# A change to a kernel

A Trainium2 kernel in raw Bass. Each change is traced through the code before it is run; then its result is given, and at the end why.

## The inputs

The reference program's inputs, by name, type and shape:

~~~text
x: float32 [16, 256, 128]
ctx_1024: float32 [16, 1601, 128]
L0_attn_Wqk: float32 [128, 256]
L0_attn_bqk: float32 [256]
L0_attn_Wv: float32 [128, 128]
L0_attn_bv: float32 [128]
L0_attn_Wn: float32 [128, 16]
L0_attn_bn: float32 [16]
L0_attn_Wo: float32 [128, 128]
L0_attn_bo: float32 [128]
L0_xattn_Wq: float32 [128, 128]
L0_xattn_Wk: float32 [128, 128]
L0_xattn_Wv: float32 [128, 128]
L0_xattn_Wo: float32 [128, 128]
L0_ffn_wqkv: float32 [2, 128, 1536]
L0_ffn_q_scale: float32 [2, 64]
L0_ffn_k_scale: float32 [2, 64]
L0_ffn_wo: float32 [2, 512, 128]
L0_ffn_ln_g: float32 [2, 128]
L0_ffn_ln_b: float32 [2, 128]
L0_ffn_w1: float32 [2, 128, 682]
L0_ffn_b1: float32 [2, 682]
L0_ffn_w2: float32 [2, 341, 128]
L0_ffn_b2: float32 [2, 128]
~~~

## The kernel

This version passes the check below. Parts that the changes do not touch are left out, as marked.

~~~python
from contextlib import ExitStack
import concourse.bass as bass
from concourse import mybir
from concourse.bass import ds
F32 = mybir.dt.float32
BF16 = mybir.dt.bfloat16
I32 = mybir.dt.int32
ALU = mybir.AluOpType
ACT = mybir.ActivationFunctionType
AX = mybir.AxisListType
P = 128
B, S, D = 16, 256, 128
T = B * S
H, HD = 16, 8
HG, HL = 4, 4
PARTS = 3
COMBOS = PARTS * PARTS
ROWS = COMBOS * HD
PAIR_DMAS = 2 * COMBOS
CTX = 1601
ST = (CTX + P - 1) // P
CTXP = ST * P
KCH = CTXP // HG
VCH = [(0, 4), (4, 7), (7, 10), (10, 13)]
CH = 512
NCH = T // CH
FH, FD = 8, 64
# ... lines 28 to 33 left out
class Own:
    def __init__(self, eng, sem, per):
        self.eng, self.sem, self.per, self.base, self.n = eng, sem, per, 0, 0
    def turn(self, i):
        assert self.n in (0, self.per), (self.n, self.per)
        self.base, self.n = i * self.per, 0
# ... lines 40 to 43 left out
    def wait(self, n=None):
        self.eng.wait_ge(self.sem, self.base + (self.n if n is None else n))
def layer_norm(nc, tag, norms, src, dst, loads=(), zeros=(), gain=None, source=None,
# ... lines 47 to 51 left out
    with ExitStack() as ctx:
        sb = lambda name, shape, dt: ctx.enter_context(nc.sbuf_tensor(f"{tag}_{name}", shape, dt))
        ps = lambda name, shape: ctx.enter_context(nc.psum_tensor(f"{tag}_{name}", shape, F32))
        sem = lambda name: ctx.enter_context(nc.semaphore(f"{tag}_{name}"))
# ... lines 56 to 62 left out
        at = [slice(n * CH, (n + 1) * CH) for n in range(NCH)]
# ... lines 64 to 67 left out
        block = ctx.enter_context(nc.Block())
        if loads or source is not None:
            @block.sync
            def _(sp):
                if source is not None:
                    for n in range(NCH):
                        sp.dma_start(src[:, at[n]], source[:, at[n]]).then_inc(arrived[n], 16)
                for tile, dram in loads:
                    sp.dma_start(tile, dram).then_inc(landed, 16)
                if loads:
                    sp.wait_ge(landed, 16 * len(loads))
        if zeros:
            @block.gpsimd
            def _(pool):
                for n, ap in enumerate(zeros):
                    pool.memset(ap, 0.0).then_inc(cleared, 1)
                    pool.wait_ge(cleared, n + 1)
# ... lines 85 to 126 left out
        def _(dve):
            def refine(g):
                done = (run * NG + g) * 3
# ... lines 130 to 183 left out
def retention_project(nc, zT, w, qp, kp, vtok, q9, k9, packed):
    with ExitStack() as ctx:
        sb = lambda name, shape, dt=F32: ctx.enter_context(nc.sbuf_tensor(f"r_{name}", shape, dt))
        ps = lambda name, shape: ctx.enter_context(nc.psum_tensor(f"r_{name}", shape, F32))
        sem = lambda name: ctx.enter_context(nc.semaphore(f"r_{name}"))
# ... lines 189 to 192 left out
        psq = [ps(f"psq{u}", [P, CH]) for u in range(2)]
        psk = [ps(f"psk{u}", [P, CH]) for u in range(2)]
        psn = [ps(f"psn{u}", [P, CH]) for u in range(2)]
        psv = [ps(f"psv{u}", [P, CH]) for u in range(2)]
        h_ready, projected, neg_bn = sem("h_ready"), sem("projected"), sem("neg_bn")
        n_exp, k_ready, hi_ready, mid_ready = sem("n_exp"), sem("k_ready"), sem("hi_ready"), sem("mid_ready")
        q_ready, v_ready, rest, last = sem("q_ready"), sem("v_ready"), sem("rest"), sem("last")
        nbn = sb("nbn", [P, 1])
        block = ctx.enter_context(nc.Block())
# ... lines 202 to 209 left out
        def _(sp):
            for m in range(2):
                sp.wait_ge(last, 2 * m + 2)
                stack_pair(sp, m, qp, kp, q9[m], k9[m], packed[m])
            for m in range(2):
                sp.wait_ge(packed[m], PAIR_DMAS * 16)
        @block.tensor
        def _(pe):
            def chunk(n, u):
                pe.wait_ge(h_ready, n + 1)
                if not isinstance(n, int):
                    pe.wait_ge(k_ready, n - 1)
                    pe.wait_ge(v_ready, n - 1)
                pe.matmul(psn[u][:, :], w["wn"][:, :], hc[u][:, :], start=True, stop=True)
                pe.matmul(psq[u][:, :], w["wq"][:, :], hc[u][:, :], start=True, stop=True)
                pe.matmul(psk[u][:, :], w["wk"][:, :], hc[u][:, :], start=True, stop=True)
                for t in range(CH // P):
                    ins = pe.matmul(psv[u][:, t * P:(t + 1) * P], hc[u][:, t * P:(t + 1) * P],
                                    w["wv"][:, :], start=True, stop=True)
                ins.then_inc(projected, 1)
            chunks(pe, chunk)
        @block.gpsimd
        def _(pool):
            def chunk(n, u):
                if not isinstance(n, int):
                    pool.wait_ge(projected, n - 1)
                pool.tensor_copy(hc[u][:, :], zT[:, ds(n * CH, CH)]).then_inc(h_ready, 1)
            chunks(pool, chunk)
# ... lines 238 to 257 left out
        def _(dve):
            with dve.Fori(0, NCH // 2) as i:
                for u in range(2):
# ... lines 261 to 263 left out
                    dve.scalar_tensor_tensor(q32[u][:, :], psq[u][:, :], w["bq"][:, 0:1], inv_n[u][:, :],
                                             ALU.add, ALU.mult).then_inc(q_ready, 1)
                    dve.tensor_tensor(vtok[:, ds(n * (CH // P), CH // P), :],
                                      psv[u][:, :].rearrange("p (t n) -> p t n", n=P),
                                      w["bv"][:, :].unsqueeze(1).broadcast_to([P, CH // P, P]),
                                      ALU.add).then_inc(v_ready, 1)
                    for m, (x, parts) in enumerate(((k32[u], kp), (q32[u], qp))):
                        dve.wait_ge(hi_ready, 2 * n + m + 1)
                        dve.tensor_tensor(x[:, :], x[:, :], parts[:, 0, at], ALU.subtract).then_inc(rest, 1)
                    for m, (x, parts) in enumerate(((k32[u], kp), (q32[u], qp))):
                        dve.wait_ge(mid_ready, 2 * n + m + 1)
                        dve.tensor_tensor(parts[:, 2, at], x[:, :], parts[:, 1, at], ALU.subtract).then_inc(last, 1)
def retention(nc, xT, w, qp, kp, vtok, causal, q9, k9, vb, packed):
    with ExitStack() as ctx:
        sb = lambda name, shape, dt=F32: ctx.enter_context(nc.sbuf_tensor(f"a_{name}", shape, dt))
        ps = lambda name, shape: ctx.enter_context(nc.psum_tensor(f"a_{name}", shape, F32))
        sem = lambda name: ctx.enter_context(nc.semaphore(f"a_{name}"))
        m0 = [sb(f"m0{r}", [P, HL, S]) for r in range(2)]
        m1 = [sb(f"m1{r}", [P, HL, P]) for r in range(2)]
        oT = [sb(f"oT{u}", [P, S]) for u in range(2)]
# ... lines 284 to 291 left out
        mixed, o_ready, out_ready, added = sem("mixed"), sem("o_ready"), sem("out_ready"), sem("added")
        block = ctx.enter_context(nc.Block())
# ... lines 294 to 301 left out
        def _(sp):
            with sp.Fori(0, B // 4 - 1) as i:
                for w2 in range(2):
                    sp.wait_ge(score1, (2 * i + w2 + 1) * 2 * HG)
                    stack_pair(sp, 2 * i + w2 + 2, qp, kp, q9[w2], k9[w2], packed[w2])
        @block.gpsimd
        def _(pool):
            def turn(n, w4):
                if not isinstance(n, int) or n >= 2:
                    pool.wait_ge(mixed, (n - 1) * HG)
                for g in range(HG):
                    lo = g * HL * HD
                    ins = pool.tensor_copy(vb[w4 % 2][:, :, g, :, HD * g:HD * (g + 1)],
                                           vtok[:, ds(2 * n, 2), lo:lo + HL * HD].rearrange("p t (h d) -> p t h d", h=HL))
                ins.then_inc(v_ready, 1)
            turns(pool, turn)
        @block.tensor
        def _(pe):
            def project_out(n, u):
                pe.wait_ge(o_ready, n + 1)
                pe.matmul(psy[:, 0:S], w["wo"][:, :], oT[u][:, :], start=True, stop=True).then_inc(out_ready, 1)
            def turn(n, w4):
# ... lines 324 to 336 left out
                def mix(g):
                    c = n * HG + g
                    if g == 0:
                        pe.wait_ge(v_ready, n + 1)
                    pe.wait_ge(masked0, c + 1)
                    pe.wait_ge(copied, c + 1)
                    for h in range(HL):
                        pe.matmul(pso[32 * h:32 * h + 32, u * S:(u + 1) * S], vb[u][:, 0, g, h, :], m0[g % 2][:, h, :],
                                  start=(g == 0), stop=False)
                    pe.wait_ge(masked1, c + 1)
                    for h in range(HL):
                        ins = pe.matmul(pso[32 * h:32 * h + 32, u * S + P:(u + 1) * S], vb[u][:, 1, g, h, :],
                                        m1[g % 2][:, h, :], start=False, stop=(g == HG - 1))
                    ins.then_inc(mixed, 1)
# ... lines 351 to 364 left out
        def _(dve):
            def add(n):
                dve.wait_ge(out_ready, n + 1)
                at = ds(n * S, S)
                dve.scalar_tensor_tensor(xT[:, at], psy[:, 0:S], w["bo"][:, 0:1], xT[:, at],
                                         ALU.add, ALU.add).then_inc(added, 1)
            def turn(n, w4):
                for g in range(HG):
                    c = n * HG + g
                    dve.wait_ge(score0, c + 1)
                    dve.tensor_tensor(m0[g % 2][:, :, 0:P], ps0[g % 2][:, :, :], diagonal,
                                      ALU.mult).then_inc(masked0, 1)
                    dve.wait_ge(score1, c + 1)
                    dve.tensor_tensor(m1[g % 2][:, :, :], ps1[g % 2][:, :, :], diagonal,
                                      ALU.mult).then_inc(masked1, 1)
                    if g == 1 and (not isinstance(n, int) or n > 0):
                        add(n - 1)
            turns(dve, turn)
            add(B - 1)
        @block.scalar
        def _(act):
            def turn(n, w4):
                u = w4 % 2
                for g in range(HG):
                    c = n * HG + g
                    act.wait_ge(score_full, c + 1)
                    act.activation(m0[g % 2][:, :, P:S], ps_full[g % 2][:, :, :], ACT.Copy).then_inc(copied, 1)
# ... lines 392 to 660 stand in the diff
    UNIT = [(0, (0, 1, 2, 3)), (0, (4, 5, 6, 7)), (1, (0, 1)), (1, (2, 3)), (1, (4, 5)), (1, (6, 7))]
    KEYS = [(0, P), (WINDOW, S)]
    NEWTON = 12
    QK = 2 * FH
    with ExitStack() as ctx:
        sb = lambda name, shape, dt=F32: ctx.enter_context(nc.sbuf_tensor(f"{tag}_{name}", shape, dt))
        ps = lambda name, shape: ctx.enter_context(nc.psum_tensor(f"{tag}_{name}", shape, F32))
        sem = lambda name: ctx.enter_context(nc.semaphore(f"{tag}_{name}"))
        hs, qz, prob = cleared
        tabA, tabB = sb("tabA", [P, 2, 2, FD]), sb("tabB", [P, 2, 2, FD])
# ... lines 671 to 682 left out
        oT = sb("oT", [P, FH // 2, S])
# ... lines 684 to 687 left out
        pss = [ps(f"pss{r}", [P, CH]) for r in range(2)]
        pso = ps("pso", [P, FH // 2, S])
        ready, shifted, qk_projected, squared = sem("ready"), sem("shifted"), sem("qk_projected"), sem("squared")
        v_projected, v_ready, summed, raw_ready = sem("v_projected"), sem("v_ready"), sem("summed"), sem("raw_ready")
        straight, halved = sem("straight"), sem("halved")
        joined, newton, scaled = sem("joined"), sem("newton"), [sem(f"scaled{t}") for t in range(2)]
        flipped, placed, scored, masked = sem("flipped"), sem("placed"), sem("scored"), sem("masked")
        negated, exped, inverted, normed = sem("negated"), sem("exped"), sem("inverted"), sem("normed")
        turned, copied, valued, o_ready = sem("turned"), sem("copied"), sem("valued"), sem("o_ready")
        placed_k, out_ready, added = sem("placed_k"), sem("out_ready"), sem("added")
        block = ctx.enter_context(nc.Block())
        def exists(n):
            return not isinstance(n, int) or 0 <= n < B
        def at_least(eng, sem, value):
            if not isinstance(value, int) or value > 0:
                eng.wait_ge(sem, value)
# ... lines 704 to 728 left out
        def _(pool):
# ... lines 730 to 736 left out
            def join(n, u, t):
                if exists(n):
                    pool.wait_ge(halved, (2 * n + t) * 2 + 2)
                    pool.wait_ge(straight, 2 * n + t + 1)
                    pool.tensor_tensor(direct[u][t][:, :, :], direct[u][t][:, :, :], turned_half[t][:, :, :],
                                       ALU.add).then_inc(joined, 1)
# ... lines 743 to 749 left out
            def turn(n, u):
                for s in range(NSU):
                    if s == 3:
                        turn_halves(n + 2, 0)
                        join(n + 2, u, 0)
                        turn_halves(n + 2, 1)
                    if s == 4:
                        join(n + 2, u, 1)
                        scale_keys(n + 2, u, 0)
                        scale_keys(n + 2, u, 1)
            pool.wait_ge(ready, 2)
            turns(pool, turn)
        @block.tensor
        def _(pe):
# ... lines 764 to 775 left out
            def project_v(n, u, t):
                if exists(n):
# ... lines 778 to 781 left out
                    pe.matmul(psvy[:, :], hs[u][:, t * P:(t + 1) * P], w["wqkv"][:, 2 * INNER:3 * INNER],
                              start=True, stop=True).then_inc(v_projected, 1)
# ... lines 784 to 794 left out
            def score(n, u, s):
                if exists(n):
                    blk, heads = UNIT[s]
                    nh, lo, hi = keys_of(s)
                    if s == 0:
                        pe.wait_ge(placed, 4 * n + 4)
                        pe.wait_ge(placed_k, 2 * n + 2)
                    at_least(pe, masked, n * NSU + s - 1)
                    for m, h in enumerate(heads):
                        ins = pe.matmul(scores_of(pss[s % 2], s)[:, m, :], qz[u][:, h, blk * P:(blk + 1) * P],
                                        kT[u][:, h // 2, lo:hi], start=True, stop=True)
                    ins.then_inc(scored, 1)
# ... lines 807 to 835 left out
            def turn(n, u):
# ... lines 837 to 856 left out
        def _(dve):
# ... lines 858 to 926 left out
            def add(n):
# ... lines 928 to 931 left out
            def turn(n, u):
# ... lines 933 to 965 left out
        def _(act):
# ... lines 967 to 980 left out
            def place(n, u, t):
# ... lines 982 to 986 left out
                for e in range(2):
                    rows = slice(64 * e, 64 * e + 64)
# ... lines 989 to 1008 left out
            def turn(n, u):
# ... lines 1010 to 1029 left out
def gated_unit(nc, tag, zT, hs, w, xT=None, out=None):
    with ExitStack() as ctx:
        sb = lambda name, shape, dt=F32: ctx.enter_context(nc.sbuf_tensor(f"{tag}_{name}", shape, dt))
        ps = lambda name, shape: ctx.enter_context(nc.psum_tensor(f"{tag}_{name}", shape, F32))
        sem = lambda name: ctx.enter_context(nc.semaphore(f"{tag}_{name}"))
# ... lines 1035 to 1040 left out
        down, added = sem("down"), sem("added")
        summed, stored = (sem("summed"), sem("stored")) if out is not None else (None, None)
        block = ctx.enter_context(nc.Block())
        if out is not None:
            @block.sync
            def _(sp):
                for n in range(NCH):
                    sp.wait_ge(summed, n + 1)
                    sp.dma_start(out[:, n * CH:(n + 1) * CH], xT[:, n * CH:(n + 1) * CH]).then_inc(stored, 16)
                sp.wait_ge(stored, 16 * NCH)
# ... lines 1051 to 1057 left out
        def _(pe):
# ... lines 1059 to 1067 left out
            def narrow(n, u):
                pe.wait_ge(gate_ready, HC * (n + 1))
                if not isinstance(n, int) or n > 0:
                    pe.wait_ge(added, n)
# ... lines 1072 to 1084 left out
        def _(act):
            with act.Fori(0, NCH) as n:
                for c in range(HC):
                    act.wait_ge(up, HC * n + c + 1)
                    act.activation(gelu[c][:, :], psg[c][:, :], ACT.Gelu,
                                   bias=w["b1"][:, HC + c:HC + c + 1]).then_inc(gelu_ready, 1)
        @block.vector
        def _(dve):
            def add(n):
                dve.wait_ge(down, n + 1)
                at = ds(n * CH, CH)
                dve.scalar_tensor_tensor(zT[:, at], psy[:, :], w["b2"][:, 0:1], zT[:, at],
                                         ALU.add, ALU.add).then_inc(added, 1)
                if out is not None:
                    dve.wait_ge(added, n + 1)
                    dve.tensor_tensor(xT[:, at], xT[:, at], zT[:, at], ALU.add).then_inc(summed, 1)
            def shift_by_bias(n):
                at = ds(n * CH, CH)
                dve.tensor_scalar(hs[:, at], hs[:, at], w["ln_b"][:, 0:1], None, ALU.add).then_inc(affine, 1)
            def chunk(n, u):
                for c in range(HC):
                    dve.wait_ge(gelu_ready, HC * n + c + 1)
                    dve.scalar_tensor_tensor(gated[u][c][:, :], psa[c][:, :], w["b1"][:, c:c + 1], gelu[c][:, :],
                                             ALU.add, ALU.mult).then_inc(gate_ready, 1)
# ... lines 1109 to 1115 left out
def build(nc, a, out):
    with ExitStack() as ctx:
        sb = lambda name, shape, dt=F32: ctx.enter_context(nc.sbuf_tensor(name, shape, dt))
        xT = sb("xT", [P, T])
        zT = sb("zT", [P, T])
# ... lines 1121 to 1123 left out
        norms = {"ones_mean": ones_mean, "eps": eps, "pick": pick, "runs": 0, "sems": [
            ctx.enter_context(nc.semaphore(f"norm_{n}")) for n in (
                "mean_ready", "centered", "square_ready", "var_ready", "log_ready", "guess_ready", "newton",
                "spread", "normed")]}
        made = ctx.enter_context(nc.semaphore("made"))
        with nc.Block() as block:
            @block.vector
            def _(dve):
                dve.memset(pick[:, :], 0.0).then_inc(made, 1)
                dve.wait_ge(made, 1)
                for c in range(4):
                    dve.memset(pick[32 * c:32 * c + 1, :], 1.0).then_inc(made, 1)
                dve.memset(ones_mean[:, :], 1.0 / D)
                dve.memset(eps[:, :], 1e-5).then_inc(made, 1)
                dve.wait_ge(made, 6)
        with ExitStack() as c1:
            w, loads = tiles_for(nc, c1, "w1", {
# ... lines 1141 to 1144 left out
            s1 = lambda name, shape, dt=F32: c1.enter_context(nc.sbuf_tensor(name, shape, dt))
            q9, k9 = ([s1(f"{x}9{m}", [P, H, 2 * S], BF16) for m in range(2)] for x in "qk")
            vb = [s1(f"vb{u}", [P, 2, HG, HL, 32]) for u in range(2)]
            layer_norm(nc, "n1", norms, xT, zT, loads,
                       [x[64:P, :, :].bitcast(F32) for x in (*q9, *k9)] + [x[:, :, :, :, :] for x in vb],
                       source=a["x"])
            qp, kp = s1("qp", [P, PARTS, T], BF16), s1("kp", [P, PARTS, T], BF16)
            vtok = s1("vtok", [P, T // P, D])
            packed = [c1.enter_context(nc.semaphore(f"packed{m}")) for m in range(2)]
            retention_project(nc, zT, w, qp, kp, vtok, q9, k9, packed)
            retention(nc, xT, w, qp, kp, vtok, w["causal"], q9, k9, vb, packed)
        with ExitStack() as c2:
            w, loads = tiles_for(nc, c2, "w2", {
# ... lines 1158 to 1174 stand in the diff
                w, more = tiles_for(nc, c3, f"w3{l}", {
                    "wqkv": (a["f_wqkv"][l], [P, 3 * INNER]), "wo": (a["f_wo"][l], [P, FH // 2, D]),
                    "cosine": (a["cosine"], [P, 2, 2, FD]), "sine": (a["sine"], [P, 2, 2, FD]),
                    "scales": (a["f_scales"][l], [P, 2, FD]), "scales_turned": (a["f_scales_turned"][l], [P, 2, FD]),
                    "window": (a["window"], [P, 2, S]), "identity": (a["identity"], [P, P]),
                    "ln_g": (a["f_ln_g"][l], [P, 1]), "ln_b": (a["f_ln_b"][l], [P, 1]),
                    "w1": (a["f_w1"][l], [P, 2 * HC * P]), "b1": (a["f_b1"][l], [P, 2 * HC]),
                    "w2": (a["f_w2"][l], [P, HC, D]), "b2": (a["f_b2"][l], [P, 1])})
                ws.append(w)
                loads += more
# ... lines 1185 to 1197 left out
                    gated_unit(nc, f"g{l}", zT, hs, w, xT, out)
def tiles_for(nc, ctx, tag, table):
    tiles = {k: ctx.enter_context(nc.sbuf_tensor(f"{tag}_{k}", shape, F32)) for k, (_, shape) in table.items()}
    return tiles, [(tiles[k][tuple(slice(None) for _ in shape)], dram) for k, (dram, shape) in table.items()]
def layouts(x, ctx_1024, L0_attn_Wqk, L0_attn_bqk, L0_attn_Wv, L0_attn_bv, L0_attn_Wn, L0_attn_bn, L0_attn_Wo,
            L0_attn_bo, L0_xattn_Wq, L0_xattn_Wk, L0_xattn_Wv, L0_xattn_Wo, L0_ffn_wqkv, L0_ffn_q_scale,
            L0_ffn_k_scale, L0_ffn_wo, L0_ffn_ln_g, L0_ffn_ln_b, L0_ffn_w1, L0_ffn_b1, L0_ffn_w2, L0_ffn_b2):
    import numpy as np
    f = lambda v: np.ascontiguousarray(np.asarray(v), dtype=np.float32)
    col = lambda v: f(v).reshape(-1, 1)
# ... lines 1208 to 1214 stand in the diff
    hmaj = np.array([h for d in range(HD) for h in range(H)])
    wqk, bqk = np.asarray(L0_attn_Wqk), np.asarray(L0_attn_bqk)
    def spread(wo):
        return f(np.asarray(wo).reshape(HG, HL, HD, D).transpose(1, 0, 2, 3).reshape(H * HD, D))
    w1 = np.zeros((DEPTH, D, 2, HC * P), np.float32)
    w1[..., 0:HID] = np.asarray(L0_ffn_w1).reshape(DEPTH, D, 2, HID)
    b1 = np.zeros((DEPTH, 2, HC * P), np.float32)
    b1[..., 0:HID] = np.asarray(L0_ffn_b1).reshape(DEPTH, 2, HID)
    w2 = np.zeros((DEPTH, HC * P, D), np.float32)
    w2[:, 0:HID] = np.asarray(L0_ffn_w2)
    qk_scales = np.stack([np.asarray(L0_ffn_q_scale), np.asarray(L0_ffn_k_scale)], 1)
    both = lambda g: f(np.broadcast_to(g(qk_scales)[:, None], (DEPTH, P, 2, FD)))
    half = np.arange(0, FD, 2, dtype=np.float32)
# ... lines 1228 to 1234 left out
    sine = np.stack([-by_scale(sin), by_scale(sin)], 2)
    tiles = lambda v: f(v.reshape(2, P, 2, FD).transpose(1, 0, 2, 3))
    cosine, sine = tiles(cosine), tiles(sine)
    window = np.full((P, 2, S), NEG, np.float32)
    for blk in range(2):
        i = blk * P + s
        window[:, blk][(t <= i) & (t >= i - WINDOW)] = 0.0
    return {
        "x": f(np.asarray(x).reshape(T, D).T),
        "r_wq": f(wqk[:, 0:D][:, dmaj]), "r_wk": f(wqk[:, D:][:, dmaj]), "r_wn": f(np.asarray(L0_attn_Wn)[:, hmaj]),
# ... lines 1245 to 1251 stand in the diff
        "f_scales": both(lambda v: v), "f_scales_turned": both(lambda v: np.roll(v, FD // 2, axis=-1)),
        "f_ln_g": f(L0_ffn_ln_g)[:, :, None], "f_ln_b": f(L0_ffn_ln_b)[:, :, None],
        "f_w1": w1.reshape(DEPTH, D, 2 * HC * P), "f_b1": f(b1.reshape(DEPTH, 2 * HC, P).transpose(0, 2, 1)),
        "f_w2": f(w2.reshape(DEPTH, HC, P, D).transpose(0, 2, 1, 3)), "f_b2": f(L0_ffn_b2)[:, :, None],
        "cosine": cosine, "sine": sine, "window": window, "identity": np.eye(P, dtype=np.float32),
        "causal": (s <= t).astype(np.float32),
    }
def kernel(**inputs):
    import numpy as _np
    import concourse.bacc as _bacc
# ... lines 1262 to 1272 left out
~~~

## The check

Each version is built for the chip and then run in the instruction-level simulator with its race detector on. The run must end, and the outputs must be finite and agree with the reference within bounds. A version can fail by a data race, a semaphore race, a deadlock, NaN or inf, wrong values, a read of memory that it has not written, or a refusal by the build. The simulator fills memory that was never written with NaN and refuses most reads of bytes that still belong to an earlier tile.

## Change 1, to the kernel above

~~~diff
--- before.py
+++ after.py
@@ -392,269 +392,241 @@
                 act.wait_ge(mixed, (n + 1) * HG)
                 act.activation(oT[u][:, :], pso[:, u * S:(u + 1) * S], ACT.Copy).then_inc(o_ready, 1)
             turns(act, turn)
-def stack_half(sp, e, tiles, queries, keys, stacked):
-    for a in range(PARTS):
-        for b in range(PARTS):
-            r = (a * PARTS + b) * HD
-            sp.dma_start(tiles["qx"][e][r:r + HD, :, :], tiles["qp"][64 * e:64 * e + 64, a, queries]).then_inc(stacked, 16)
-            sp.dma_start(tiles["kx"][e][r:r + HD, :, :], tiles["kp"][64 * e:64 * e + 64, b, :]).then_inc(stacked, 16)
-def cross_start(nc, zT, w, tiles):
-    with ExitStack() as ctx:
-        sb = lambda name, shape, dt=F32: ctx.enter_context(nc.sbuf_tensor(f"xq_{name}", shape, dt))
-        ps = lambda name, shape: ctx.enter_context(nc.psum_tensor(f"xq_{name}", shape, F32))
-        sem = lambda name: ctx.enter_context(nc.semaphore(f"xq_{name}"))
-        qp, kp, cT, vnext = tiles["qp"], tiles["kp"], tiles["cT"], tiles["vnext"]
-        rest = [sb(f"rest{u}", [P, CH]) for u in range(4)]
-        psq = [ps(f"psq{u}", [P, CH]) for u in range(4)]
-        psv = [ps(f"psv{c}", [P, CH]) for c in range(4)]
-        projected, hi_ready, rest_ready = sem("projected"), sem("hi_ready"), sem("rest_ready")
-        mid_ready, lo_ready, stacked = sem("mid_ready"), sem("lo_ready"), sem("stacked")
-        v_projected, v_copied = sem("v_projected"), sem("v_copied")
-        block = ctx.enter_context(nc.Block())
-        def groups(eng, body):
-            body(0, KCH, kp, lambda u: slice(u * KCH, (u + 1) * KCH))
-            with eng.Fori(1, NCH // 4 + 1) as i:
-                body(i, CH, qp, lambda u: ds((4 * (i - 1) + u) * CH, CH))
-        @block.sync
-        def _(sp):
-            kx, qx = tiles["kx"][0], tiles["qx"][0]
-            for b, ready in enumerate((hi_ready, mid_ready, lo_ready)):
-                sp.wait_ge(ready, 4)
-                for a in range(PARTS):
-                    r = (a * PARTS + b) * HD
-                    sp.dma_start(kx[r:r + HD, :, :], kp[0:64, b, :]).then_inc(stacked, 16)
-            for a, ready in enumerate((hi_ready, mid_ready, lo_ready)):
-                sp.wait_ge(ready, 5)
-                for b in range(PARTS):
-                    r = (a * PARTS + b) * HD
-                    sp.dma_start(qx[r:r + HD, :, :], qp[0:64, a, 0:S]).then_inc(stacked, 16)
-            sp.wait_ge(stacked, 2 * COMBOS * 16)
-        @block.tensor
-        def _(pe):
-            for c in range(4):
-                pe.matmul(psq[c][:, 0:KCH], w["wk"][:, :], cT[:, c * KCH:(c + 1) * KCH],
-                          start=True, stop=True).then_inc(projected, 1)
-            with pe.Fori(1, NCH // 4 + 1) as i:
-                for u in range(4):
-                    pe.wait_ge(rest_ready, 4 * (i - 1) + u + 1)
-                    pe.matmul(psq[u][:, :], w["wq"][:, :], zT[:, ds((4 * (i - 1) + u) * CH, CH)],
-                              start=True, stop=True).then_inc(projected, 1)
-            for c, (a, b) in enumerate(VCH):
-                for j in range(a, b):
-                    ins = pe.matmul(psv[c][:, (j - a) * P:(j - a + 1) * P], cT[:, j * P:(j + 1) * P],
-                                    w["wv"][:, :], start=True, stop=True)
-                ins.then_inc(v_projected, 1)
-        @block.scalar
-        def _(act):
-            def group(i, width, parts, at):
-                for u in range(4):
-                    act.wait_ge(projected, 4 * i + u + 1)
-                    act.activation(parts[:, 0, at(u)], psq[u][:, 0:width], ACT.Copy).then_inc(hi_ready, 1)
-                for u in range(4):
-                    act.wait_ge(rest_ready, 4 * i + u + 1)
-                    act.activation(parts[:, 1, at(u)], rest[u][:, 0:width], ACT.Copy).then_inc(mid_ready, 1)
-            groups(act, group)
-            for c, (a, b) in enumerate(VCH):
-                act.wait_ge(v_projected, c + 1)
-                act.activation(vnext[:, a:b, :], psv[c][:, 0:(b - a) * P].rearrange("p (t n) -> p t n", n=P),
-                               ACT.Copy).then_inc(v_copied, 1)
-        @block.vector
-        def _(dve):
-            def group(i, width, parts, at):
-                for u in range(4):
-                    dve.wait_ge(hi_ready, 4 * i + u + 1)
-                    if not isinstance(i, int):
-                        dve.wait_ge(lo_ready, 4 * (i - 1) + u + 1)
-                    dve.tensor_tensor(rest[u][:, 0:width], psq[u][:, 0:width], parts[:, 0, at(u)],
-                                      ALU.subtract).then_inc(rest_ready, 1)
-                for u in range(4):
-                    dve.wait_ge(mid_ready, 4 * i + u + 1)
-                    dve.tensor_tensor(parts[:, 2, at(u)], rest[u][:, 0:width], parts[:, 1, at(u)],
-                                      ALU.subtract).then_inc(lo_ready, 1)
-            groups(dve, group)
-def cross_attention(nc, xT, w, tiles, context):
+def cross_attention(nc, zT, xT, w, tiles, context):
+    PAIRS = HG * ST // 2
     UNITS = HG * ST
-    NSTACK = 2 * COMBOS * 16
-    K_AT = {9: 0, 16: 1, 22: 2, 29: 3}
-    V_AT = {32: 0, 35: 1, 42: 2, 45: 3}
-    WO_AT = 3
-    NP = 4
+    PACKED = 2 * PARTS * HL * 16
+    SLOT = [p % 3 for p in range(18)] + [0, 1, 2, 3, 0, 1, 2, 3]
+    O_AT, K_AT, Q_AT, V_AT = 2, {4: 0, 6: 1, 8: 2, 10: 3}, 12, {14: 0, 16: 1, 18: 2, 20: 3}
+    assert len(SLOT) == PAIRS
     with ExitStack() as ctx:
         sb = lambda name, shape, dt=F32: ctx.enter_context(nc.sbuf_tensor(f"x_{name}", shape, dt))
         ps = lambda name, shape: ctx.enter_context(nc.psum_tensor(f"x_{name}", shape, F32))
         sem = lambda name: ctx.enter_context(nc.semaphore(f"x_{name}"))
-        cT, kx, qx, kp, vnext = (tiles[k] for k in ("cT", "kx", "qx", "kp", "vnext"))
-        krest = sb("krest", [P, KCH])
-        v = tiles["v"]
-        probs = [sb(f"probs{r}", [P, HL, S]) for r in range(NP)]
+        cT, v = tiles["cT"], tiles["v"]
+        kp, krest = sb("kp", [P, PARTS, CTXP], BF16), sb("krest", [P, KCH])
+        qp, qrest = sb("qp", [P, PARTS, S], BF16), sb("qrest", [P, S])
+        kx = [sb(f"kx{u}", [P, HG, CTXP], BF16) for u in range(2)]
+        qx = [sb(f"qx{u}", [P, HG, PARTS * S], BF16) for u in range(2)]
+        vnext = sb("vnext", [P, ST, D])
+        probs = [[sb(f"probs{s}{y}", [P, 2, 2, S]) for y in range(2)] for s in range(4)]
         oT = sb("oT", [P, S])
-        pss = [ps(f"pss{r}", [P, HL, S]) for r in range(2)]
-        acc = [ps(f"acc{r}", [P, CH]) for r in range(2)]
-        psk = ps("psk", [P, CH])
-        psv = ps("psv", [P, CH])
-        c_landed, stacked = sem("c_landed"), [sem(f"stacked{e}") for e in range(2)]
-        k_projected, k_cut, v_projected, v_copied, v_set = (
-            sem("k_projected"), sem("k_cut"), sem("v_projected"), sem("v_copied"), sem("v_set"))
+        pss = [ps(f"pss{b}", [P, 2, 2, S]) for b in range(3)]
+        acc = ps("acc", [P, CH])
+        psp = ps("psp", [P, CH])
+        c_landed = [sem(f"c_landed{u}") for u in range(2)]
+        stacked = [sem(f"stacked{u}") for u in range(2)]
+        projected, freed = sem("projected"), sem("freed")
+        k_cut, q_cut, v_set, v_copied = sem("k_cut"), sem("q_cut"), sem("v_set"), sem("v_copied")
         scored, weighed, mixed, o_ready = sem("scored"), sem("weighed"), sem("mixed"), sem("o_ready")
-        out_ready, added = sem("out_ready"), sem("added")
         block = ctx.enter_context(nc.Block())
+        def o_use(n):
+            return 10 * n + 18
+        def k_use(m, c):
+            return 10 * m - 1 + c if not isinstance(m, int) or m else c
+        def q_use(m):
+            return 10 * m + 3 if not isinstance(m, int) or m else 4
+        def v_use(m, c):
+            return 10 * m + 4 + c if not isinstance(m, int) or m else 5 + c
         def turns(eng, body):
-            body(0, 0)
+            body(0, 0, 0)
             with eng.Fori(0, B // 2 - 1) as i:
-                body(2 * i + 1, 1)
-                body(2 * i + 2, 0)
-            body(B - 1, 1, last=True)
+                body(2 * i + 1, 1, i)
+                body(2 * i + 2, 0, i + 1)
+            body(B - 1, 1, B // 2 - 1, last=True)
         @block.sync
         def _(sp):
-            def load(n):
-                sp.dma_start(cT[:, :], context[ds(n, 1), :, :].rearrange("a p s -> (a p) s")).then_inc(c_landed, 16)
-            def stack(n, e):
-                stack_half(sp, e, tiles, ds(n * S, S), slice(0, CTXP), stacked[e])
-            def turn(n, par, last=False):
-                if not (isinstance(n, int) and n == 0):
-                    sp.wait_ge(scored, n * UNITS)
-                stack(n, 1)
+            def load(m, par):
+                sp.dma_start(cT[par][:, :], context[ds(m, 1), :, :].rearrange("a p s -> (a p) s")).then_inc(c_landed[par], 16)
+            def stack(m, par):
+                sp.wait_ge(k_cut, 3 * HG * (m + 1))
+                for r in range(HL):
+                    for b in range(PARTS):
+                        to = 32 * r + HD * b
+                        sp.dma_start(kx[par][to:to + HD, :, :], kp[32 * r:32 * r + 32, b, :]).then_inc(stacked[par], 16)
+                sp.wait_ge(q_cut, 3 * (m + 1))
+                for r in range(HL):
+                    for b in range(PARTS):
+                        to = 32 * r + HD * b
+                        sp.dma_start(qx[par][to:to + HD, :, :],
+                                     qp[32 * r:32 * r + 32, :, :].rearrange("p a l -> p (a l)")).then_inc(stacked[par], 16)
+            def turn(n, par, half, last=False):
                 if not last:
-                    sp.wait_ge(k_cut, (n + 1) * 4 * HG)
-                    stack(n + 1, 0)
-                    if not (isinstance(n, int) and n == B - 2):
-                        sp.wait_ge(v_projected, (n + 1) * HG)
-                        load(n + 2)
-            load(1)
-            turn(0, 0)
-            with sp.Fori(1, B - 2) as i:
-                turn(i, None)
-            turn(B - 2, 0)
-            turn(B - 1, 1, last=True)
+                    sp.wait_ge(scored, n * PAIRS + 1)
+                    stack(n + 1, 1 - par)
+                    if not (isinstance(n, int) and n + 3 >= B):
+                        sp.wait_ge(projected, v_use(n + 1, 3) + 1)
+                        load(n + 3, 1 - par)
+            load(1, 1)
+            stack(0, 0)
+            sp.wait_ge(projected, v_use(0, 3) + 1)
+            load(2, 0)
+            turn(0, 0, 0)
+            with sp.Fori(0, (B - 4) // 2) as i:
+                turn(2 * i + 1, 1, i)
+                turn(2 * i + 2, 0, i + 1)
+            turn(B - 3, 1, 0)
+            turn(B - 2, 0, 0)
+            sp.wait_ge(stacked[1], B // 2 * PACKED)
         @block.tensor
         def _(pe):
-            def project_keys(m, c):
-                pe.wait_ge(c_landed, m * 16)
-                if not (isinstance(m, int) and m == 1 and c == 0):
-                    pe.wait_ge(k_cut, ((m - 1) * HG + c) * 4 - 2)
-                pe.matmul(psk[:, 0:KCH], w["wk"][:, :], cT[:, c * KCH:(c + 1) * KCH],
-                          start=True, stop=True).then_inc(k_projected, 1)
-            def project_values(m, c):
-                if not (isinstance(m, int) and m == 1 and c == 0):
-                    pe.wait_ge(v_copied, (m - 1) * HG + c)
-                if c == 0 and not (isinstance(m, int) and m < 2):
-                    pe.wait_ge(added, m - 1)
+            def begin(use):
+                if not (isinstance(use, int) and use == 0):
+                    pe.wait_ge(freed, use)
+            def project_keys(m, par, half, c):
+                if c == 0 and not (isinstance(m, int) and m == 0):
+                    pe.wait_ge(c_landed[par], (half + 1 - (1 - par)) * 16 if par == 0 else (half + 1) * 16)
+                begin(k_use(m, c))
+                pe.matmul(psp[:, 0:KCH], w["wk"][:, :], cT[par][:, c * KCH:(c + 1) * KCH],
+                          start=True, stop=True).then_inc(projected, 1)
+            def project_queries(m):
+                begin(q_use(m))
+                pe.matmul(psp[:, 0:S], w["wq"][:, :], zT[:, ds(m * S, S)], start=True, stop=True).then_inc(projected, 1)
+            def project_values(m, par, c):
+                begin(v_use(m, c))
                 for j in range(*VCH[c]):
-                    ins = pe.matmul(psv[:, (j - VCH[c][0]) * P:(j - VCH[c][0] + 1) * P], cT[:, j * P:(j + 1) * P],
+                    ins = pe.matmul(psp[:, (j - VCH[c][0]) * P:(j - VCH[c][0] + 1) * P], cT[par][:, j * P:(j + 1) * P],
                                     w["wv"][:, :], start=True, stop=True)
-                ins.then_inc(v_projected, 1)
-            def score(n, u):
-                g, j = u // ST, u % ST
-                if u % (UNITS // 2) == 0:
-                    wanted = (n + g // 2) * NSTACK
-                    if not (isinstance(n, int) and n == 0 and g == 0):
-                        pe.wait_ge(stacked[g // 2], wanted)
-                if not (isinstance(n, int) and n == 0 and u < 2):
-                    pe.wait_ge(weighed, n * UNITS + u - 1)
-                for h in range(HL):
-                    hh = (g % 2) * HL + h
-                    ins = pe.matmul(pss[u % 2][:, h, :], kx[g // 2][:, hh, j * P:(j + 1) * P], qx[g // 2][:, hh, :],
-                                    start=True, stop=True)
-                ins.then_inc(scored, 1)
-            def mix(n, par, u):
-                g, j = u // ST, u % ST
-                if j == 0:
-                    pe.wait_ge(v_set, n * HG + g + 1)
-                if u == 0 and not (isinstance(n, int) and n < 2):
-                    pe.wait_ge(o_ready, n - 1)
-                pe.wait_ge(weighed, n * UNITS + u + 1)
-                for h in range(HL):
-                    ins = pe.matmul(acc[par][32 * h:32 * h + 32, 0:S], v[:, j, g, h, :],
-                                    probs[u % NP][:, h, :], start=(u == 0), stop=(u == UNITS - 1))
-                ins.then_inc(mixed, 1)
+                ins.then_inc(projected, 1)
             def project_out(n):
                 pe.wait_ge(o_ready, n + 1)
-                pe.matmul(psv[:, 0:S], w["wo"][:, :], oT[:, :], start=True, stop=True).then_inc(out_ready, 1)
-            def turn(n, par, last=False):
+                begin(o_use(n))
+                pe.matmul(psp[:, 0:S], w["wo"][:, :], oT[:, :], start=True, stop=True).then_inc(projected, 1)
+            def score(n, par, half, p):
+                if p == 0:
+                    pe.wait_ge(stacked[par], (half + 1) * PACKED)
+                if not (isinstance(n, int) and n == 0 and p < 1):
+                    pe.wait_ge(weighed, n * UNITS + (0, 1)[p] if p < 2 else n * UNITS + 2 * p - 1)
+                for e in range(2):
+                    g, j = divmod(2 * p + e, ST)
+                    for a in range(PARTS):
+                        for r in range(HL):
+                            rows = slice(32 * r, 32 * r + PARTS * HD)
+                            ins = pe.matmul(pss[(2 * p + r // 2) % 3][:, r % 2, e, :], kx[par][rows, g, j * P:(j + 1) * P],
+                                            qx[par][rows, g, a * S:(a + 1) * S], start=(a == 0), stop=(a == PARTS - 1))
+                ins.then_inc(scored, 1)
+            def mix(n, p):
+                if p == 0 and not (isinstance(n, int) and n == 0):
+                    pe.wait_ge(o_ready, n)
+                pe.wait_ge(weighed, n * UNITS + 2 * p + 2)
+                for e in range(2):
+                    u = 2 * p + e
+                    g, j = divmod(u, ST)
+                    if j == 0:
+                        pe.wait_ge(v_set, n * HG + g + 1)
+                    for r in range(HL):
+                        ins = pe.matmul(acc[32 * r:32 * r + 32, 0:S], v[:, j, g, r, :],
+                                        probs[SLOT[p]][r // 2][:, r % 2, e, :], start=(u == 0), stop=(u == UNITS - 1))
+                ins.then_inc(mixed, 1)
+            def turn(n, par, half, last=False):
                 first = isinstance(n, int) and n == 0
-                for u in range(UNITS):
-                    if u + 2 < UNITS:
-                        score(n, u + 2)
-                    elif not last:
-                        score(n + 1, u + 2 - UNITS)
-                    mix(n, par, u)
-                    if u == WO_AT and not first:
+                for p in range(PAIRS):
+                    if p == 0 and not first:
+                        mix(n - 1, PAIRS - 1)
+                    if p + 1 < PAIRS:
+                        score(n, par, half, p + 1)
+                    if p == O_AT and not first:
                         project_out(n - 1)
-                    if u in K_AT and not last:
-                        project_keys(n + 1, K_AT[u])
-                    if u in V_AT and not last:
-                        project_values(n + 1, V_AT[u])
-            score(0, 0)
-            score(0, 1)
+                    if p in K_AT and not last:
+                        project_keys(n + 1, 1 - par, half, K_AT[p])
+                    if p == Q_AT and not last:
+                        project_queries(n + 1)
+                    if p in V_AT and not last:
+                        project_values(n + 1, 1 - par, V_AT[p])
+                    if p > 0:
+                        mix(n, p - 1)
+                    if p + 1 == PAIRS and not last:
+                        score(n + 1, 1 - par, half + par, 0)
+            for c in range(HG):
+                project_keys(0, 0, 0, c)
+            project_queries(0)
+            for c in range(HG):
+                project_values(0, 0, c)
+            score(0, 0, 0, 0)
             turns(pe, turn)
+            mix(B - 1, PAIRS - 1)
             project_out(B - 1)
         @block.scalar
         def _(act):
-            def turn(n, par, last=False):
-                for u in range(UNITS):
-                    act.wait_ge(scored, n * UNITS + u + 1)
-                    if not (isinstance(n, int) and n == 0 and u < NP):
-                        act.wait_ge(mixed, n * UNITS + u - NP + 1)
-                    act.activation(probs[u % NP][:, :, :], pss[u % 2][:, :, :], ACT.Sigmoid,
-                                   scale=HD ** -0.5).then_inc(weighed, 1)
+            def turn(n, par, half, last=False):
+                first = isinstance(n, int) and n == 0
+                for p in range(PAIRS):
+                    before = max((q for q in range(p) if SLOT[q] == SLOT[p]), default=None)
+                    if before is None:
+                        before = max(q for q in range(PAIRS) if SLOT[q] == SLOT[p]) - PAIRS
+                    act.wait_ge(scored, n * PAIRS + p + 1)
+                    if not (first and before < 0):
+                        act.wait_ge(mixed, n * PAIRS + before + 1)
+                    for y in range(2):
+                        act.activation(probs[SLOT[p]][y][:, :, :, :], pss[(2 * p + y) % 3][:, :, :, :], ACT.Sigmoid,
+                                       scale=HD ** -0.5).then_inc(weighed, 1)
             turns(act, turn)
         @block.vector
         def _(dve):
             def cut_keys(m, c):
                 at = slice(c * KCH, (c + 1) * KCH)
-                done = ((m - 1) * HG + c) * 4
-                dve.wait_ge(k_projected, (m - 1) * HG + c + 1)
-                dve.tensor_copy(kp[:, 0, at], psk[:, 0:KCH]).then_inc(k_cut, 1)
+                use, done = k_use(m, c), (m * HG + c) * 3
+                dve.wait_ge(projected, use + 1)
+                dve.tensor_copy(kp[:, 0, at], psp[:, 0:KCH]).then_inc(k_cut, 1)
                 dve.wait_ge(k_cut, done + 1)
-                dve.tensor_tensor(krest[:, :], psk[:, 0:KCH], kp[:, 0, at], ALU.subtract).then_inc(k_cut, 1)
+                dve.tensor_tensor(krest[:, :], psp[:, 0:KCH], kp[:, 0, at], ALU.subtract).then_inc(freed, 1)
+                dve.wait_ge(freed, use + 1)
+                dve.tensor_copy(kp[:, 1, at], krest[:, :]).then_inc(k_cut, 1)
                 dve.wait_ge(k_cut, done + 2)
-                dve.tensor_copy(kp[:, 1, at], krest[:, :]).then_inc(k_cut, 1)
-                dve.wait_ge(k_cut, done + 3)
                 dve.tensor_tensor(kp[:, 2, at], krest[:, :], kp[:, 1, at], ALU.subtract).then_inc(k_cut, 1)
+            def cut_queries(m):
+                use, done = q_use(m), m * 3
+                dve.wait_ge(projected, use + 1)
+                dve.tensor_copy(qp[:, 0, :], psp[:, 0:S]).then_inc(q_cut, 1)
+                dve.wait_ge(q_cut, done + 1)
+                dve.tensor_tensor(qrest[:, :], psp[:, 0:S], qp[:, 0, :], ALU.subtract).then_inc(freed, 1)
+                dve.wait_ge(freed, use + 1)
+                dve.tensor_copy(qp[:, 1, :], qrest[:, :]).then_inc(q_cut, 1)
+                dve.wait_ge(q_cut, done + 2)
+                dve.tensor_tensor(qp[:, 2, :], qrest[:, :], qp[:, 1, :], ALU.subtract).then_inc(q_cut, 1)
             def copy_values(m, c):
                 a, b = VCH[c]
-                dve.wait_ge(v_projected, (m - 1) * HG + c + 1)
+                dve.wait_ge(projected, v_use(m, c) + 1)
                 dve.tensor_copy(vnext[:, a:b, :],
-                                psv[:, 0:(b - a) * P].rearrange("p (t n) -> p t n", n=P)).then_inc(v_copied, 1)
+                                psp[:, 0:(b - a) * P].rearrange("p (t n) -> p t n", n=P)).then_inc(freed, 1)
             def set_values(n, g):
+                dve.wait_ge(freed, v_use(n, 3) + 1)
                 if not (isinstance(n, int) and n == 0):
-                    dve.wait_ge(v_copied, n * HG)
-                    dve.wait_ge(mixed, (n - 1) * UNITS + (g + 1) * ST)
+                    dve.wait_ge(mixed, (n - 1) * PAIRS + ((g + 1) * ST + 1) // 2)
                 lo = g * HL * HD
                 dve.tensor_copy(v[:, :, g, :, HD * g:HD * (g + 1)],
                                 vnext[:, :, lo:lo + HL * HD].rearrange("p j (h d) -> p j h d", h=HL)).then_inc(v_set, 1)
-            def take_out(n, par):
-                dve.wait_ge(mixed, (n + 1) * UNITS)
-                dve.tensor_copy(oT[:, :], acc[par][:, 0:S]).then_inc(o_ready, 1)
+            def take_out(n):
+                dve.wait_ge(mixed, (n + 1) * PAIRS)
+                dve.tensor_copy(oT[:, :], acc[:, 0:S]).then_inc(o_ready, 1)
             def add(n):
-                dve.wait_ge(out_ready, n + 1)
+                dve.wait_ge(projected, o_use(n) + 1)
                 at = ds(n * S, S)
-                dve.tensor_tensor(xT[:, at], psv[:, 0:S], xT[:, at], ALU.add).then_inc(added, 1)
-            def turn(n, par, last=False):
+                dve.tensor_tensor(xT[:, at], psp[:, 0:S], xT[:, at], ALU.add).then_inc(freed, 1)
+            def turn(n, par, half, last=False):
                 first = isinstance(n, int) and n == 0
                 if not first:
-                    take_out(n - 1, 1 - par)
-                for g in range(1, HG):
-                    set_values(n, g)
-                if not first:
+                    take_out(n - 1)
+                    set_values(n, 3)
                     add(n - 1)
                 if not last:
-                    dve.wait_ge(stacked[1], (n + 1) * NSTACK)
-                    cut_keys(n + 1, 0)
-                if not last:
-                    cut_keys(n + 1, 1)
-                    cut_keys(n + 1, 2)
-                if not last:
-                    cut_keys(n + 1, 3)
-                    copy_values(n + 1, 0)
-                    copy_values(n + 1, 1)
-                if not last:
-                    copy_values(n + 1, 2)
-                    copy_values(n + 1, 3)
-                    set_values(n + 1, 0)
-            set_values(0, 0)
+                    dve.wait_ge(stacked[par], (half + 1) * PACKED)
+                    for c in range(HG):
+                        cut_keys(n + 1, c)
+                    cut_queries(n + 1)
+                    for c in range(HG):
+                        copy_values(n + 1, c)
+                    for g in range(HG - 1):
+                        set_values(n + 1, g)
+            for c in range(HG):
+                cut_keys(0, c)
+            cut_queries(0)
+            for c in range(HG):
+                copy_values(0, c)
+            for g in range(HG):
+                set_values(0, g)
             turns(dve, turn)
-            take_out(B - 1, 1)
+            take_out(B - 1)
             add(B - 1)
 def local_attention(nc, tag, zT, w, cleared):
     NSU = 6
@@ -1158,17 +1130,10 @@
                 "wq": (a["x_wq"], [P, D]), "wk": (a["x_wk"], [P, D]), "wv": (a["x_wv"], [P, D]),
                 "wo": (a["x_wo"], [P, D])})
             s2 = lambda name, shape, dt=F32: c2.enter_context(nc.sbuf_tensor(f"x_{name}", shape, dt))
-            tiles = {"cT": s2("cT", [P, CTXP]), "qp": s2("qp", [P, PARTS, T], BF16),
-                     "kp": s2("kp", [P, PARTS, CTXP], BF16), "vnext": s2("vnext", [P, ST, D]),
-                     "v": s2("v", [P, ST, HG, HL, 32]),
-                     "kx": [s2(f"kx{e}", [P, H // 2, CTXP], BF16) for e in range(2)],
-                     "qx": [s2(f"qx{e}", [P, H // 2, S], BF16) for e in range(2)]}
-            loads.append((tiles["cT"][:, :], a["context"][0, :, :]))
-            layer_norm(nc, "n2", norms, xT, zT, loads,
-                       [x[64:P, :, :].bitcast(F32) for x in (*tiles["qx"], *tiles["kx"])]
-                       + [tiles["v"][:, :, :, :, :]])
-            cross_start(nc, zT, w, tiles)
-            cross_attention(nc, xT, w, tiles, a["context"])
+            tiles = {"cT": [s2(f"cT{u}", [P, CTXP]) for u in range(2)], "v": s2("v", [P, ST, HG, HL, 32])}
+            loads.append((tiles["cT"][0][:, :], a["context"][0, :, :]))
+            layer_norm(nc, "n2", norms, xT, zT, loads, [tiles["v"][:, :, :, :, :]])
+            cross_attention(nc, zT, xT, w, tiles, a["context"])
         with ExitStack() as c3:
             ws, loads = [], []
             for l in range(DEPTH):
@@ -1208,7 +1173,7 @@
     rep = lambda v: f(np.broadcast_to(np.asarray(v), (P, np.asarray(v).shape[-1])))
     s = np.arange(P)[:, None]
     t = np.arange(S)[None, :]
-    halves = np.array([(e * 8 + h) * HD + d for e in range(2) for d in range(HD) for h in range(8)])
+    rows = np.array([(HL * g + r) * HD + d for r in range(HL) for d in range(HD) for g in range(HG)])
     context = np.zeros((B, D, CTXP), np.float32)
     context[:, :, 0:CTX] = np.asarray(ctx_1024).transpose(0, 2, 1)
     dmaj = np.array([h * HD + d for d in range(HD) for h in range(H)])
@@ -1245,7 +1210,7 @@
         "r_wv": f(L0_attn_Wv), "r_bq": col(bqk[0:D][dmaj]), "r_bk": col(bqk[D:][dmaj]),
         "r_bn": col(np.asarray(L0_attn_bn)[hmaj]), "r_bv": rep(L0_attn_bv), "r_wo": spread(L0_attn_Wo),
         "r_bo": col(L0_attn_bo),
-        "x_wq": f(np.asarray(L0_xattn_Wq).T[:, halves]), "x_wk": f(np.asarray(L0_xattn_Wk).T[:, halves]),
+        "x_wq": f(np.asarray(L0_xattn_Wq).T[:, rows]), "x_wk": f(np.asarray(L0_xattn_Wk).T[:, rows]),
         "x_wv": f(np.asarray(L0_xattn_Wv).T), "x_wo": spread(np.asarray(L0_xattn_Wo).T),
         "context": context,
         "f_wqkv": f(L0_ffn_wqkv), "f_wo": f(np.asarray(L0_ffn_wo).reshape(DEPTH, FH // 2, P, D).transpose(0, 2, 1, 3)),
~~~

### Trace

1. The hunks in order.
- Hunk 1 removes `stack_half` and `cross_start`. It rewrites `cross_attention` around `kp`, `krest`, `qp`, `qrest`, `kx`, `qx`, `vnext`, `probs`, `oT`; PSUM `pss` x3, `acc`, `psp`; and semaphores `c_landed`, `stacked` (two each), `projected`, `freed`, `k_cut`, `q_cut`, `v_set`, `v_copied`, `scored`, `weighed`, `mixed`, `o_ready`.
- Hunk 2 makes `cT` two tiles and clears only `v`.
- Hunks 3 and 4 replace `halves` with `rows` for the columns of `x_wq` and `x_wk`.

2. Space. ST = 13, UNITS = 52, PAIRS = 26, CTXP = 1664, KCH = 416. One `pss` is 4096 B, two banks; three take 6, and `acc` and `psp` make 8 of 8. SBUF bytes per partition: xT+zT 32768, cT 13312, v 26624, kp 9984, krest 1664, qp 1536, qrest 1024, kx 26624, qx 12288, vnext 6656, probs 32768, oT 1024. That is about 166 KB, plus small weights. It fits.

3. Do row tiles share a bank in `score`? Rows start at 32r with K = 24. The output is `pss[(2 * p + r // 2) % 3][:, r % 2, e, :]`, and one `r % 2` slice is 2 x 256 fp32, a whole bank. The four row tiles therefore use four banks, so no two of them access the same bank at the same time, which the Trainium skill's PSUM page rules out for different row tiles. Group e=0 ends before the e=1 start clears its bank.

4. `pss` reuse. Pair p takes tensor indices 2p and 2p+1 mod 3. For p >= 2 the earlier users are 2p-3 and 2p-2, so `weighed` n*52+2p-1 covers them. At p=1, tensor 0 was used at index 0 of this turn and the wait is n*52+1. At p=0 the wait is n*52, everything of the previous turn. This closes.

5. `probs` slots. ACT at p=0 waits for pair 22 of the turn before, p=3 for pair 0, p=18 for pair 15, p=21 (slot 3) for pair 25 of the turn before. On PE, iteration p issues `score` p+1 and then `mix` p-1, so pair p-3 is mixed before ACT needs its slot. No cycle here.

6. Stacking. Permutation `rows` puts (r, d, g) at partition 32r+4d+g, so 32 source partitions map to `[8, 4, 1664]` as d, g. Before `cut_keys(n+1)` rewrites `kp`, DVE waits `stacked[par]` at (half+1)*PACKED: n=1 needs one stack on tile 1, n=2 (half 1) two on tile 0. `stack(n+1)` into `kx[1-par]` waits `scored` n*26+1, after every score of n-1. These are covered.

7. Values. `set_values(n+1, g)` waits `mixed` at n*26 + 7, 13, 20 for g = 0, 1, 2, the pairs that read those groups. `set_values(n,3)` comes after `take_out(n-1)`. `acc` restarts only after `o_ready` n. Pads of `context` are zeros, so padded values contribute nothing. Closed.

8. `cT` loads. SP issues `load(1, 1)`, then `load(2, 0)` after `projected` 9, then `load(n + 3, 1 - par)`. Tile 0 of batch 0 came through `layer_norm`, so `c_landed[0]` reaches 16 with batch 2, 32 with batch 4. PE waits `(half + 1 - (1 - par)) * 16 if par == 0 else (half + 1) * 16`.
- n=0: `project_keys(1, 1, 0, c)` waits `c_landed[1]` >= 16. Right.
- n=2: body(2, 0, 1) calls `project_keys(3, 1, 1, c)` and waits 32. Loads 1 and 3. Right.
- n=1: body(1, 1, 0) calls `project_keys(2, 0, 0, c)`. The passed `half` is that of n=1, namely 0, so the wait is (0+1-1)*16 = 0.
- n=3: half=1 gives 16, while batch 4 needs 32. The last, n=13, has half=6, 96 where 112 is needed.
Every even batch is thus one load short.

9. Does something else order `load(2, 0)` before that read? PE did wait `stacked[1]` >= PACKED for `score(1, ...)` at the end of turn 0, and those DMAs were issued on SP after `load(2, 0)`. The Trainium skill's DMA page says that completion is not FIFO per issuing engine: a later DMA on fewer engines says nothing about an earlier one on 16. The kx copies have 8 destination partitions against 32 source partitions, so at most 8 engines; the load, 128 partitions, uses 16. No other line waits on `c_landed[0]`. PE's read of `cT[0]` in turn 1 is therefore unordered with the DMA write: a data race.

10. `psp` use numbers. Prologue: keys 0-3, queries 4, values 5-8. Turn 0: 9-17. `o_use(0)` = 18 at turn 1, then keys 19-22. For n up to 14 the formula 10n+18 equals (n+2)*9+n uses before it. `freed` goes up once per use: the key and query subtracts, `copy_values`, and `add`.

11. The last `project_out(B - 1)`. `o_use(15)` = 168. No batch 16 is projected, so uses before it are 16*9 + 15 = 159, and `freed` stops at 159. `begin(168)` waits for 168, and the next increment is `add(15)` on DVE, which itself waits `projected` >= 169. PE and DVE wait on each other for ever. This is a certain hang on every schedule, at the very end of the function.

12. Remaining places. `krest` reuse: the next subtract waits `k_cut` done+1, which includes the previous chunk's third increment. SP's `turn(B - 3)` skips its load because 13+3 = 16; the loop's last load is batch 15. `v_copied` is unused and harmless. DVE `tensor_copy` and `tensor_tensor` each read at most one PSUM operand. Nothing more.

13. Weighing. Two faults stand: the short `c_landed[0]` wait, and the final wait of 168 on a count that ends at 159. The hang is certain, but it lies after batch 15. The unordered read occurs already in turn 1, where the race detector should object, since the value 0 makes the wait empty regardless of timing. A detector that took one queue's DMAs as FIFO would miss it and leave the hang. The forecast is a data race on `cT[0]` first, with the deadlock behind it.

Verdict before the run: it fails with a data race (chance of passing: 2 in 100).

### Result

The version failed with a data race.

~~~text
RaceCondition: Single-core race (core 0)
READ(x_cT0) without proper synchronization with prior op WRITE(x_cT0) that updates x_c_landed0 to 16, but this READ only waited on x_c_landed0 >= 0. The prior op is SDMA packets on HWDGE queue of SP (qSPDynamicHW) engines 0,1,2,3,4,5,6,7,8,9,10,11,12,13,14,15 (#193 on engine 0).
Prior Instruction I-2427 :  SP DMACopy wait:S[x_projected]>=9 out=[dt.float32@x_cT0_set:[[1664, 128], [1, 1664]]] in=[dt.float32@in_context_set+425984:[[1664, 128], [1, 1664]]] queue=qSPDynamicHW mode=Copy oob_is_err=True cce_op=AluOpType.bypass single_packet=False ant_dge_precooked=True  update:S[x_c_landed0]+=16
Current Instruction I-3797 :  PE Matmult wait:S[x_freed]>=R[PE_tmp_3794] out=[dt.float32@x_psp_set:[[512, 128], [1, 416]]] in=[dt.float32@x_cT0_set:[[1664, 128], [1, 416]], dt.float32@w2_wk_set:[[128, 128], [1, 128]]] start_tensor_calc=True stop_tensor_calc=True tile_size=(128, 128) tile_position=(0, 0)  update:S[x_projected]++1
~~~

## Trying a fix

Steps 8 and 9 found this. The READ of `x_cT0` is `project_keys` for batch 2, waiting on `x_c_landed0` >= 0; the WRITE is `load(2, 0)`, which brings that semaphore to 16. The patch also mends step 11's final wait, whose count 168 should be 159.

~~~diff
--- before.py
+++ after.py
@@ -422,5 +422,5 @@
         block = ctx.enter_context(nc.Block())
         def o_use(n):
-            return 10 * n + 18
+            return 10 * n + (9 if isinstance(n, int) and n == B - 1 else 18)
         def k_use(m, c):
             return 10 * m - 1 + c if not isinstance(m, int) or m else c
@@ -476,5 +476,5 @@
             def project_keys(m, par, half, c):
                 if c == 0 and not (isinstance(m, int) and m == 0):
-                    pe.wait_ge(c_landed[par], (half + 1 - (1 - par)) * 16 if par == 0 else (half + 1) * 16)
+                    pe.wait_ge(c_landed[par], (half + 1) * 16)
                 begin(k_use(m, c))
                 pe.matmul(psp[:, 0:KCH], w["wk"][:, :], cT[par][:, c * KCH:(c + 1) * KCH],
~~~

With the caller's `half`, batch 2 waits for 16, batch 4 for 32 and batch 14 for 112, exactly the loads issued; each next load of a tile follows the value projections, so no cycle forms. The last output projection waits for 159 frees, and `add(15)` for 160 projections. No space is added. The remaining risk is a fault in stacking or values that the early race hid; the other counts close when recounted. Chance of passing: 88 in 100.

The patched version passed the check.

The pass bears out that all waits close through batch 15 and that the values agree; the patched version was not run on a chip. Both hunks ran together, so neither is proven alone. The patch cures the race by asking for the load that fills the tile, and corrects a count. It gives up nothing: both `cT` tiles and their early loads stay.

## Why change 1 failed

The deciding rule is in the Trainium skill's DMA page: only the full increment means that the data has landed. Before the change one tile had one semaphore, and batch m waited for `m * 16`, its own load. A chip could read stale partitions of `cT[0]`; the failing version was not run on one.

The second fault has its own rule: a wait on `freed` before a use of the one shared buffer must equal the uses really issued before it. Before the change the output projection had its own semaphore, `out_ready`, so its count did not depend on the projections of a next batch.

The trace in hindsight. Step 8 decided it, and step 9 closed off the `stacked[1]` detour. Step 8 is too wide in "Every even batch is thus one load short": batch 0 arrives through `layer_norm` with no wait on `c_landed[0]`, so seven batches, 2 to 14, are short.

The first result settles the doubt in step 13: here the detector does not take the queue's later DMAs, on at most 8 engines, as proof of the earlier load on 16.

The second fault, in steps 10 and 11, recounts to 159. Its hang was never seen, since the race came first. The patched version does not have it: `o_use(B - 1)` now gives 10 * 15 + 9 = 159.

To carry over. When one DMA stream is split into two alternating buffers with a semaphore each, tabulate for each parity the loads issued so far against the wait value at the first and last trip, with the arguments the caller really passes. Do not let the semaphore of a later DMA from the same queue that uses fewer engines stand in for it. Where a closed formula numbers the uses of a shared buffer, recount it for the last trip, which skips some of them.
